# Gated attention mixing and gated SiLU feed-forward block over four batches

A Trainium2 kernel in raw Bass, and a series of changes to it. Each change is traced through the code, then its result is given.

The kernel processes B = 4 batches in two phases, with one program per engine and semaphores counted across batches as the only ordering between them. In the first phase the tensor engine projects the context, forms scores in the four `sc` banks, transposes the softmaxed tiles, and mixes `xT` with them into the two banks `slot[:, 1, 0]` and `slot[:, 1, 1]`. The scalar engine, or for `xT` the pool, writes the high float32r part of each operand and the vector engine or the pool writes the low remainder, so that two or three products stand in for one float32 matmul. Meanwhile the twelve weight pieces pass through `wraw`: the scalar engine copies each into `Whi`, and `weights_check` counts elements that were not exact, writing its flags back over `wraw`. The second phase runs the feed-forward units and adds the low weight part only if that count is not zero.

## The inputs

The reference program's inputs, by name, type and shape:

~~~text
x: float32 [4, 512, 512]
ctx_1024: float32 [4, 512, 256]
g_xattn: float32 [1]
g_ffn: float32 [1]
L0_xattn_Wq: float32 [128, 256]
L0_xattn_bq: float32 [128]
L0_xattn_Wk: float32 [128, 256]
L0_xattn_bk: float32 [128]
L0_ffn_gate_w: float32 [1408, 512]
L0_ffn_up_w: float32 [1408, 512]
L0_ffn_down_w: float32 [512, 1408]
L0_ffn_gate_s: float32 [1408]
L0_ffn_up_s: float32 [1408]
L0_ffn_down_s: float32 [512]
~~~

## The kernel

This version passes the check below.

~~~python
import concourse.bass as bass
from concourse import mybir
from concourse.alu_op_type import AluOpType as ALU
from contextlib import ExitStack
P = 128
B, S, C, D, F = 4, 512, 256, 128, 1408
T = S // P
CT = C // P
NU = F // P
NP = 3 * T
EPS = 1e-5
HI, LO = 0, 1
Q, K = 0, 1
GATE, UP, DOWN = 0, 1, 2
W3 = 3
WARM_UP = 18
DMA = 16
EVENTS = [("unit", 1), ("unit", 2), ("unit", 3), ("unit", 4), ("unit", 5), ("turn", (0, 1)),
          ("unit", 6), ("turn", (2,)), ("unit", 7), ("turn", (3,)), ("unit", 8), ("unit", 9), ("unit", 10),
          ("unit", NU)]
LAST_EVENTS = [e for e in EVENTS if e[0] == "unit" and e[1] < NU]
NE = len(EVENTS)
NTURN = sum(e[0] == "turn" for e in EVENTS)
STATS_AFTER, NORM_AFTER = 2, 4
def flamingo_kernel(nc, x, xT, ctxT, wqk, bqk, gates, w3, scales, down_s, out):
    f32, f32r, i32 = mybir.dt.float32, mybir.dt.float32r, mybir.dt.int32
    ACT = mybir.ActivationFunctionType
    AX = mybir.AxisListType
    ds = bass.ds
    x_rows = x.rearrange("b (t p) n -> b p t n", p=P)
    out_rows = out.rearrange("b (t p) n -> b p t n", p=P)
    xT_rows = xT.rearrange("b (k p) l -> b p k l", p=P)
    ctxT_rows = ctxT.rearrange("b (c p) s -> b p c s", p=P)
    with ExitStack() as stack:
        def sb(name, shape, dt=f32):
            return stack.enter_context(nc.sbuf_tensor(name, shape, dt))
        def sem(name):
            return stack.enter_context(nc.semaphore(name))
        X = sb("X", [P, B * T, S])
        Whi = sb("Whi", [P, W3, T * F], f32r)
        wraw = sb("wraw", [P, W3, F])
        actT = sb("actT", [P, 2, 2, T, S], f32r)
        mixT = sb("mixT", [P, 2, T, S], f32r)
        work = sb("work", [P, T, S])
        xraw = sb("xraw", [P, T, S])
        craw = sb("craw", [P, CT, S])
        csp = sb("csp", [P, 2, CT, S], f32r)
        qks = sb("qks", [P, 2, 2, S], f32r)
        wqs = sb("wqs", [P, 2, 2, CT, D], f32r)
        dsb = sb("dsb", [P, S])
        ident = sb("ident", [P, P])
        ones = sb("ones", [P, 1])
        half = sb("half", [P, T])
        zero = sb("zero", [P, 1])
        start = sb("start", [P, 2])
        epst = sb("epst", [P, T])
        bias = sb("bias", [P, 2])
        g2 = sb("g2", [P, 2])
        tg = sb("tg", [P, 2])
        usc = sb("usc", [P, 2, NU])
        st = sb("st", [P, T, 6])
        mv = sb("mv", [P, T, 2])
        ve = sb("ve", [P, T])
        rs = sb("rs", [P, T])
        ms = sb("ms", [P, T])
        s1 = sb("s1", [P, B * T])
        nb = sb("nb", [P, B * T])
        nmax = sb("nmax", [P, T])
        rsum = sb("rsum", [P, T])
        rinv = sb("rinv", [P, T])
        odd = sb("odd", [P, NP])
        oddp = sb("oddp", [P, 1])
        flag = sb("flag", [1, 1], i32)
        wqraw = work[:, 0, :]
        hid = work[:, 2:4, :]
        scaled = [work[:, 0, :], work[:, 1, :], wraw[:, 0, F - S:F], wraw[:, 1, F - S:F]]
        Whi_flat = Whi[:, :, :].rearrange("p m f -> p (m f)")
        wlo_gu = csp[:, :, :, :].rearrange("p a c s -> p (a c s)")
        wlo_dn = qks[:, :, :, :].rearrange("p a c s -> p (a c s)")
        actf = actT[:, :, :, :, :].rearrange("p e a k s -> p (e a k s)")
        Xf = X[:, :, :].rearrange("p t n -> p (t n)")
        def fl(ap):
            return ap.bitcast(f32)
        sc = stack.enter_context(nc.psum_tensor("sc", [P, T, S], f32))
        slot = stack.enter_context(nc.psum_tensor("slot", [P, 2, 2, S], f32))
        ctx_in, wqk_in, small_in, xt_in, x_in, const_in = (sem(n) for n in (
            "ctx_in", "wqk_in", "small_in", "xt_in", "x_in", "const_in"))
        w_in = [sem(f"w_in{n}") for n in range(W3)]
        ident_set, ident_ready = sem("ident_set"), sem("ident_ready")
        wqk_hi, wqk_lo, ctx_hi, ctx_lo = sem("wqk_hi"), sem("wqk_lo"), sem("ctx_hi"), sem("ctx_lo")
        proj_done, qk_hi, qk_lo = sem("proj_done"), sem("qk_hi"), sem("qk_lo")
        score_done, max_ready, exp_done, inv_ready, attn_ready = (sem(n) for n in (
            "score_done", "max_ready", "exp_done", "inv_ready", "attn_ready"))
        turned, turned_hi, turned_lo = sem("turned"), sem("turned_hi"), sem("turned_lo")
        xt_hi, xt_lo = sem("xt_hi"), sem("xt_lo")
        stats_raw, stats_ready, pool_step, scale_ready, tanh_ready = (sem(n) for n in (
            "stats_raw", "stats_ready", "pool_step", "scale_ready", "tanh_ready"))
        xt_scaled, const_set = sem("xt_scaled"), sem("const_set")
        x1_added, mix_scaled, shifted, mix_done, mix_free = sem("x1_added"), sem("mix_scaled"), sem("shifted"), sem("mix_done"), sem("mix_free")
        w_hi, w_checked, odd_summed, odd_total, flag_ready, dsb_ready = (sem(n) for n in (
            "w_hi", "w_checked", "odd_summed", "odd_total", "flag_ready", "dsb_ready"))
        stats2_raw, stats2_ready, rstd2_ready, normed = (sem(n) for n in (
            "stats2_raw", "stats2_ready", "rstd2_ready", "normed"))
        slot_ready, slot_free, silu_done, hid_hi, hid_lo, down_done = (sem(n) for n in (
            "slot_ready", "slot_free", "silu_done", "hid_hi", "hid_lo", "down_done"))
        out_free, bank_done, y_ready, y_last, y_out = (sem(n) for n in ("out_free", "bank_done", "y_ready", "y_last", "y_out"))
        raw_in, wlo_gu_ready, wlo_dn_ready = sem("raw_in"), sem("wlo_gu_ready"), sem("wlo_dn_ready")
        block = stack.enter_context(nc.Block())
        def by_weights(eng, program):
            eng.wait_ge(flag_ready, 1)
            some = eng.value_load(flag[0:1, 0:1], min_val=0, max_val=1)
            with eng.If(some > 0):
                program(True)
            with eng.Else():
                program(False)
        def events(b, last):
            for j, (kind, what) in enumerate(LAST_EVENTS if last else EVENTS):
                yield kind, what, b * NE + 1 + j, (1 + j) % 2
        @block.sync
        def _(sp):
            def load_piece(j, n):
                sp.dma_start(wraw[:, n, :], w3[ds(W3 * j + n, 1)].rearrange("o p f -> (o p) f")).then_inc(w_in[n], DMA)
            sp.dma_start(wqraw.rearrange("p (m c d) -> p m c d", m=2, c=CT),
                         wqk.rearrange("m (c p) d -> p m c d", p=P)).then_inc(wqk_in, DMA)
            sp.dma_start(craw[:, :, :], ctxT_rows[0]).then_inc(ctx_in, DMA)
            sp.dma_start(bias[:, :], bqk).then_inc(small_in, DMA)
            sp.dma_start(g2[:, :], gates.partition_broadcast(P)).then_inc(small_in, DMA)
            def load_context(b):
                sp.wait_ge(ctx_lo, b)
                sp.dma_start(craw[:, :, :], ctxT_rows[ds(b, 1)].rearrange("o p c s -> (o p) c s")).then_inc(ctx_in, DMA)
            def load_x(b):
                sp.wait_ge(x_in, b * DMA)
                sp.dma_start(Xf[:, ds(b * (T * S), T * S)].rearrange("p (t n) -> p t n", n=S),
                             x_rows[ds(b, 1)].rearrange("o p t n -> (o p) t n")).then_inc(x_in, DMA)
            def loads(b, more):
                if more:
                    load_context(b + 2)
                sp.wait_ge(xt_lo, (b + 1) * T)
                sp.dma_start(xraw[:, :, :], xT_rows[ds(b + 1, 1)].rearrange("o p k l -> (o p) k l")).then_inc(xt_in, DMA)
                for n in range(W3):
                    sp.wait_ge(w_checked, b * W3 + n + 1)
                    load_piece(b + 1, n)
                    if n == 0 and more:
                        load_x(b + 2)
            sp.dma_start(xraw[:, :, :], xT_rows[0]).then_inc(xt_in, DMA)
            load_context(1)
            sp.dma_start(X[:, 0:T, :], x_rows[0]).then_inc(x_in, DMA)
            load_piece(0, 0)
            sp.dma_start(usc[:, :, :].rearrange("p a u -> p (a u)"), scales).then_inc(const_in, DMA)
            sp.dma_start(dsb[:, :], down_s.partition_broadcast(P)).then_inc(const_in, DMA)
            load_piece(0, 1)
            load_piece(0, 2)
            load_x(1)
            with sp.Fori(0, B - 2) as b:
                loads(b, True)
            loads(B - 2, False)
            def phase_b(general):
                def raw_weights(b, i):
                    u, c = b * NU + i, (i % NU) * P
                    if not isinstance(b, int) or u > 0:
                        sp.wait_ge(wlo_dn_ready, u)
                    for m in (GATE, UP):
                        sp.dma_start(wraw[:, m, 0:T * P].rearrange("p (k c) -> p k c", c=P),
                                     w3[m * T:(m + 1) * T, :, c:c + P].rearrange("k p c -> p k c")).then_inc(raw_in, DMA)
                    for q in range(T):
                        at = (i % NU) * S + q * P
                        sp.dma_start(wraw[:, DOWN, q * P:(q + 1) * P],
                                     w3[DOWN * T + at // F, :, at % F:at % F + P]).then_inc(raw_in, DMA)
                def batch(b, last):
                    if general:
                        for kind, i, _, _ in events(b, last):
                            if kind == "unit":
                                raw_weights(b, i)
                    if not last:
                        sp.wait_ge(y_ready, (b + 1) * T)
                        sp.dma_start(out_rows[ds(b, 1)].rearrange("o p t n -> (o p) t n"),
                                     Xf[:, ds(b * (T * S), T * S)].rearrange("p (t n) -> p t n", n=S)).then_inc(y_out, DMA)
                    else:
                        for t, done, count in ((0, y_ready, b * T + 1), (1, y_last, 1), (2, y_ready, b * T + 2), (3, y_last, 2)):
                            sp.wait_ge(done, count)
                            sp.dma_start(out_rows[b][:, t, :], X[:, b * T + t, :]).then_inc(y_out, DMA)
                if general:
                    raw_weights(0, 0)
                with sp.Fori(0, B - 1) as b:
                    batch(b, False)
                batch(B - 1, True)
                sp.wait_ge(y_out, (B - 1 + T) * DMA)
            by_weights(sp, phase_b)
        @block.tensor
        def _(pe):
            MM = nc.tensor.matmul
            def project(b):
                pe.wait_ge(ctx_hi, b + 1)
                for m in (Q, K):
                    steps = [(wp, cp, c) for wp, cp in ((HI, HI), (LO, HI), (HI, LO)) for c in range(CT)]
                    for n, (wp, cp, c) in enumerate(steps):
                        if m == Q and n == 2 * CT:
                            pe.wait_ge(ctx_lo, b + 1)
                        last = MM(slot[:, 0, m, :], wqs[:, wp, m, c, :], csp[:, cp, c, :],
                                  start=(n == 0), stop=(n == len(steps) - 1))
                    last.then_inc(proj_done, 1)
            def scores(b):
                pe.wait_ge(qk_lo, 2 * b + 2)
                for t in range(T):
                    for n, (qp, kp) in enumerate(((HI, HI), (LO, HI), (HI, LO))):
                        last = MM(sc[:, t, :], qks[:, qp, Q, t * P:(t + 1) * P], qks[:, kp, K, :],
                                  start=(n == 0), stop=(n == 2))
                    last.then_inc(score_done, 1)
            def turn(bank, src, k):
                for t in range(T):
                    last = nc.tensor.transpose(bank[:, t * P:(t + 1) * P], src[:, t, k * P:(k + 1) * P], ident[:, :])
                return last
            def turn_attention(b):
                pe.wait_ge(attn_ready, (b + 1) * T)
                for k in range(T):
                    last = turn(sc[:, k, :], work, k)
                    if k % 2:
                        last.then_inc(turned, 1)
            def mix(b, t):
                pe.wait_ge(mix_free, b * T + t + 1)
                pe.wait_ge(xt_lo, b * T + t + 1)
                steps = ([(k, xp, HI) for k in range(T) for xp in (HI, LO)] + [(k, HI, LO) for k in range(T)])
                for n, (k, xp, ap) in enumerate(steps):
                    if t == 0 and k % 2 == 0 and xp == HI:
                        pe.wait_ge((turned_hi, turned_lo)[ap], 2 * b + k // 2 + 1)
                    last = MM(slot[:, 1, t % 2, :], actT[:, 0, xp, k, t * P:(t + 1) * P], mixT[:, ap, k, :],
                              start=(n == 0), stop=(n == len(steps) - 1))
                last.then_inc(mix_done, 1)
            pe.wait_ge(ident_ready, 2)
            for n in range(WARM_UP):
                MM(sc[:, 0, 0:P], ident[:, :], ident[:, :], start=True, stop=True)
            pe.wait_ge(wqk_lo, 1)
            project(0)
            scores(0)
            with pe.Fori(0, B - 1) as b:
                turn_attention(b)
                project(b + 1)
                mix(b, 0)
                scores(b + 1)
                for t in range(1, T):
                    mix(b, t)
            turn_attention(B - 1)
            mix(B - 1, 0)
            mix(B - 1, 1)
            mix(B - 1, 2)
            mix(B - 1, 3)
            pe.wait_ge(normed, T)
            for k in range(T):
                last = turn(sc[:, k, :], xraw, k)
                if k % 2:
                    last.then_inc(turned, 1)
            pe.wait_ge(odd_summed, 1)
            MM(slot[0:1, 0, 0, 0:1], oddp[:, 0:1], ones[:, 0:1], start=True, stop=True).then_inc(odd_total, 1)
            def phase_b(general):
                parts = ((HI, HI), (HI, LO), (LO, HI))[:3 if general else 2]
                def gate_up(b, i, s, first=False):
                    c, buf = (i % NU) * P, (b + 1 + i // NU) % 2
                    if general:
                        pe.wait_ge(wlo_gu_ready, b * NU + i + 1)
                    steps = [(m, k, n) for m in (GATE, UP) for k in range(T) for n in range(len(parts))]
                    if first:
                        steps.sort(key=lambda step: (step[2], step[1]))
                    for m, k, n in steps:
                        wp, ap = parts[n]
                        if first and m == GATE and k % 2 == 0 and n < 2:
                            if ap == HI:
                                pe.wait_ge(turned_hi, 2 * B + k // 2 + 1)
                            else:
                                pe.wait_ge(out_free, k + 2)
                        w = Whi[:, m, k * F + c:k * F + c + P] if wp == HI else wlo_gu[:, (m * T + k) * P:(m * T + k + 1) * P]
                        last = MM(slot[:, s, m, :], w, actf[:, ds(buf * (2 * T * S) + (ap * T + k) * S, S)],
                                  start=(k == 0 and n == 0), stop=(k == T - 1 and n == len(parts) - 1))
                    last.then_inc(slot_ready, 1)
                def down(b, i, high_first):
                    by_tile = [(t, n) for t in range(T) for n in range(len(parts))]
                    pe.wait_ge(hid_hi if high_first else hid_lo, b * NU + i + 1)
                    if general:
                        pe.wait_ge(wlo_dn_ready, b * NU + i + 1)
                    for step, (t, n) in enumerate(sorted(by_tile, key=lambda tn: tn[1] > 0) if high_first else by_tile):
                        if i == 0 and n == 0:
                            pe.wait_ge(out_free, b * T + t + 1)
                        if high_first and step == T:
                            pe.wait_ge(hid_lo, b * NU + i + 1)
                        wp, hp = parts[n]
                        w = Whi[:, DOWN, i * S:(i + 1) * S] if wp == HI else wlo_dn[:, 0:S]
                        last = MM(sc[:, t, :], mixT[:, hp, i % T, t * P:(t + 1) * P], w,
                                  start=(i == 0 and n == 0), stop=(i == NU - 1 and n == len(parts) - 1))
                        if i == NU - 1 and n == len(parts) - 1:
                            last.then_inc(bank_done, 1)
                    if i < NU - 1:
                        last.then_inc(down_done, 1)
                def batch(b, last):
                    late = last and not general
                    for kind, what, e, s in events(b, last):
                        pe.wait_ge(slot_free, e + 1)
                        if kind == "unit":
                            gate_up(b, what, s)
                            if not (late and what == NU - 2):
                                for i in range(what - (2 if late and what == NU - 1 else 1), what):
                                    down(b, i, False)
                        else:
                            for n, k in enumerate(what):
                                if k == 0:
                                    pe.wait_ge(normed, (b + 2) * T)
                                turned_now = turn(slot[:, s, n, :], xraw, k)
                            turned_now.then_inc(slot_ready, 1)
                    if last:
                        down(b, NU - 1, True)
                gate_up(0, 0, 0, first=True)
                pe.wait_ge(mix_scaled, 2)
                with pe.Fori(0, B - 1) as b:
                    batch(b, False)
                batch(B - 1, True)
            by_weights(pe, phase_b)
        @block.scalar
        def _(act):
            A = nc.scalar.activation
            def context_hi(b):
                act.wait_ge(ctx_in, (b + 1) * DMA)
                if not isinstance(b, int) or b > 0:
                    act.wait_ge(proj_done, 2 * b)
                A(csp[:, HI, :, :], craw[:, :, :], ACT.Copy).then_inc(ctx_hi, 1)
            def project_hi(b):
                for m in (Q, K):
                    act.wait_ge(proj_done, 2 * b + m + 1)
                    A(qks[:, HI, m, :], slot[:, 0, m, :], ACT.Identity, bias=bias[:, m:m + 1]).then_inc(qk_hi, 1)
            def exp(b):
                for t in range(T):
                    act.wait_ge(max_ready, b * T + t + 1)
                    A(work[:, t, :], sc[:, t, :], ACT.Exp, bias=nmax[:, t:t + 1],
                      accum_out=rsum[:, t:t + 1]).then_inc(exp_done, 1)
            def softmax(b):
                exp(b)
                for t in range(T):
                    act.wait_ge(inv_ready, 2 * b + t // 2 + 1)
                    A(work[:, t, :], work[:, t, :], ACT.Copy, scale=rinv[:, t:t + 1]).then_inc(attn_ready, 1)
            def turned_hi_half(b, h, dst):
                act.wait_ge(turned, 2 * b + h + 1)
                A(dst[:, 2 * h:2 * h + 2, :], sc[:, 2 * h:2 * h + 2, :], ACT.Copy).then_inc(turned_hi, 1)
            def shift(b, tiles):
                act.wait_ge(scale_ready, b + 1)
                for t in tiles:
                    row = Xf[:, ds(b * (T * S) + t * S, S)]
                    A(row, row, ACT.Identity, bias=nb[:, ds(b * T + t, 1)]).then_inc(shifted, 1)
            def weights_hi(j, n):
                act.wait_ge(w_in[n], (j + 1) * DMA)
                A(Whi_flat[:, ds((j * W3 + n) * F, F)], wraw[:, n, :], ACT.Copy).then_inc(w_hi, 1)
            act.wait_ge(wqk_in, DMA)
            A(wqs[:, HI, :, :, :].rearrange("p m c d -> p (m c d)"), wqraw, ACT.Copy).then_inc(wqk_hi, 1)
            context_hi(0)
            act.wait_ge(small_in, 2 * DMA)
            A(tg[:, :], g2[:, :], ACT.Tanh).then_inc(tanh_ready, 1)
            project_hi(0)
            context_hi(1)
            exp(0)
            weights_hi(0, 0)
            def attend(b, more, more2):
                for h in range(2):
                    turned_hi_half(b, h, mixT[:, HI])
                if more:
                    project_hi(b + 1)
                shift(b, (0, 1))
                if more2:
                    context_hi(b + 2)
                weights_hi(b, 1)
                if more:
                    shift(b, (2, 3))
                    softmax(b + 1)
                weights_hi(b, 2)
                if more:
                    weights_hi(b + 1, 0)
            with act.Fori(0, B - 2) as b:
                attend(b, True, True)
            attend(B - 2, True, False)
            attend(B - 1, False, False)
            def scaled_mix(t):
                act.wait_ge(mix_done, (B - 1) * T + t + 1)
                A(work[:, t - 2, :], slot[:, 1, t % 2, :], ACT.Identity, bias=nb[:, (B - 1) * T + t:(B - 1) * T + t + 1],
                  scale=s1[:, (B - 1) * T + t:(B - 1) * T + t + 1]).then_inc(mix_scaled, 1)
            scaled_mix(2)
            scaled_mix(3)
            for h in range(2):
                turned_hi_half(B, h, actT[:, 1, HI])
            def phase_b(general):
                def unit(b, i, e, s):
                    act.wait_ge(slot_ready, e + 1)
                    A(craw[:, s, :], slot[:, s, GATE, :], ACT.Silu, scale=usc[:, GATE, i % NU:i % NU + 1]).then_inc(silu_done, 1)
                    act.wait_ge(slot_free, e + 3)
                    A(mixT[:, HI, (i % NU) % T, :], hid[:, s, :], ACT.Copy).then_inc(hid_hi, 1)
                def batch(b, last):
                    for kind, what, e, s in events(b, last):
                        if kind == "unit":
                            unit(b, what, e, s)
                        else:
                            act.wait_ge(slot_ready, e + 1)
                            A(actf[:, ds((b % 2) * (2 * T * S) + (HI * T + what[0]) * S, len(what) * S)],
                              slot[:, s, 0:len(what), :].rearrange("p k s -> p (k s)"), ACT.Copy).then_inc(turned_hi, 1)
                unit(0, 0, 0, 0)
                with act.Fori(0, B - 1) as b:
                    batch(b, False)
                batch(B - 1, True)
            by_weights(act, phase_b)
        @block.vector
        def _(dve):
            V = nc.vector
            def project_lo(b):
                for m in (Q, K):
                    dve.wait_ge(qk_hi, 2 * b + m + 1)
                    V.scalar_tensor_tensor(out=qks[:, LO, m, :], in0=slot[:, 0, m, :], scalar=bias[:, m:m + 1],
                                           in1=fl(qks[:, HI, m, :]), op0=ALU.add, op1=ALU.subtract).then_inc(qk_lo, 1)
            def row_stats(b, tiles, raw):
                for t in tiles:
                    V.bn_stats(st[:, t, :], Xf[:, ds(b * (T * S) + t * S, S)]).then_inc(raw, 1)
            def mean_variance(ready):
                for t in range(T):
                    last = V.bn_aggr(mv[:, t, :], st[:, t, :])
                last.then_inc(ready, 1)
            def softmax_max(b, n):
                for t in range(0, T, n):
                    dve.wait_ge(score_done, b * T + t + n)
                    V.tensor_reduce(nmax[:, t:t + n], sc[:, t:t + n, :], AX.X, ALU.max, negate=True).then_inc(max_ready, n)
            def inverse_sums(b, h):
                dve.wait_ge(exp_done, b * T + 2 * h + 2)
                V.reciprocal(rinv[:, 2 * h:2 * h + 2], rsum[:, 2 * h:2 * h + 2]).then_inc(inv_ready, 1)
            def turned_lo_half(b, h, dst, done, n):
                dve.wait_ge(turned_hi, 2 * b + h + 1)
                V.tensor_tensor(dst[:, LO, 2 * h:2 * h + 2, :], sc[:, 2 * h:2 * h + 2, :],
                                fl(dst[:, HI, 2 * h:2 * h + 2, :]), ALU.subtract).then_inc(done, n)
            def x1(b, t):
                dve.wait_ge(mix_done, b * T + t + 1)
                dve.wait_ge(shifted, b * T + t + 1)
                row = Xf[:, ds(b * (T * S) + t * S, S)]
                V.scalar_tensor_tensor(out=row, in0=slot[:, 1, t % 2, :], scalar=s1[:, ds(b * T + t, 1)],
                                       in1=row, op0=ALU.mult, op1=ALU.add).then_inc(mix_free, 1)
            def weights_check(j, n):
                dve.wait_ge(w_hi, j * W3 + n + 1)
                V.scalar_tensor_tensor(out=wraw[:, n, :], in0=wraw[:, n, :], scalar=1.0,
                                       in1=fl(Whi_flat[:, ds((j * W3 + n) * F, F)]), op0=ALU.mult, op1=ALU.not_equal,
                                       accum_out=odd[:, ds(j * W3 + n, 1)]).then_inc(w_checked, 1)
            def norm(b):
                dve.wait_ge(rstd2_ready, b + 1)
                for t in range(T):
                    V.tensor_scalar(xraw[:, t, :], Xf[:, ds(b * (T * S) + t * S, S)], mv[:, t, 0:1], rs[:, t:t + 1],
                                    ALU.subtract, ALU.mult).then_inc(normed, 1)
            dve.wait_ge(wqk_hi, 1)
            V.tensor_tensor(wqs[:, LO, :, :, :].rearrange("p m c d -> p (m c d)"), wqraw,
                            fl(wqs[:, HI, :, :, :].rearrange("p m c d -> p (m c d)")), ALU.subtract).then_inc(wqk_lo, 1)
            dve.wait_ge(ctx_hi, 1)
            V.tensor_tensor(csp[:, LO, :, :], craw[:, :, :], fl(csp[:, HI, :, :]), ALU.subtract).then_inc(ctx_lo, 1)
            project_lo(0)
            softmax_max(0, 1)
            for h in range(2):
                inverse_sums(0, h)
                dve.wait_ge(inv_ready, h + 1)
                for t in (2 * h, 2 * h + 1):
                    V.tensor_scalar(work[:, t, :], work[:, t, :], rinv[:, t:t + 1], None, ALU.mult).then_inc(attn_ready, 1)
            dve.wait_ge(x_in, DMA)
            row_stats(0, range(T), stats_raw)
            dve.wait_ge(stats_raw, T)
            mean_variance(stats_ready)
            def attend(b):
                for h in range(2):
                    turned_lo_half(b, h, mixT, turned_lo, 1)
                project_lo(b + 1)
                weights_check(b, 0)
                dve.wait_ge(x_in, (b + 2) * DMA)
                dve.wait_ge(scale_ready, b + 1)
                row_stats(b + 1, (0,), stats_raw)
                x1(b, 0)
                row_stats(b + 1, (1,), stats_raw)
                softmax_max(b + 1, 2)
                row_stats(b + 1, (2,), stats_raw)
                inverse_sums(b + 1, 0)
                row_stats(b + 1, (3,), stats_raw)
                inverse_sums(b + 1, 1)
                dve.wait_ge(stats_raw, (b + 2) * T)
                x1(b, 1)
                mean_variance(stats_ready)
                weights_check(b, 1)
                x1(b, 2)
                weights_check(b, 2)
                x1(b, 3)
            with dve.Fori(0, B - 1) as b:
                attend(b)
            for h in range(2):
                turned_lo_half(B - 1, h, mixT, turned_lo, 1)
            weights_check(B - 1, 0)
            x1(B - 1, 0)
            dve.wait_ge(scale_ready, B)
            row_stats(0, range(T), stats2_raw)
            dve.wait_ge(stats2_raw, T)
            mean_variance(stats2_ready)
            x1(B - 1, 1)
            weights_check(B - 1, 1)
            dve.wait_ge(xt_lo, B * T)
            norm(0)
            weights_check(B - 1, 2)
            dve.wait_ge(w_checked, NP)
            V.reduce_sum(oddp[:, :], odd[:, :], AX.X).then_inc(odd_summed, 1)
            turned_lo_half(B, 0, actT[:, 1], out_free, 2)
            dve.wait_ge(odd_total, 1)
            V.tensor_scalar(flag[:, :], slot[0:1, 0, 0, 0:1], 0.0, None, ALU.is_gt).then_inc(flag_ready, 1)
            turned_lo_half(B, 1, actT[:, 1], out_free, 2)
            dve.wait_ge(const_in, 2 * DMA)
            V.tensor_scalar(dsb[:, :], dsb[:, :], tg[:, 1:2], None, ALU.mult).then_inc(dsb_ready, 1)
            def phase_b(general):
                def unit(b, i, e, s):
                    if not (isinstance(b, int) and b == 0 and i == 0):
                        dve.wait_ge(hid_lo, b * NU + i)
                    dve.wait_ge(silu_done, b * NU + i + 1)
                    V.scalar_tensor_tensor(out=hid[:, s, :], in0=slot[:, s, UP, :], scalar=usc[:, UP, i % NU:i % NU + 1],
                                           in1=craw[:, s, :], op0=ALU.mult, op1=ALU.mult).then_inc(slot_free, 1)
                    dve.wait_ge(hid_hi, b * NU + i + 1)
                    V.tensor_tensor(mixT[:, LO, (i % NU) % T, :], hid[:, s, :], fl(mixT[:, HI, (i % NU) % T, :]),
                                    ALU.subtract).then_inc(hid_lo, 1)
                def batch(b, last):
                    turns = 0
                    for kind, what, e, s in events(b, last):
                        if kind == "unit":
                            if what == STATS_AFTER + 1 and not last:
                                dve.wait_ge(stats2_raw, (b + 2) * T)
                            unit(b, what, e, s)
                            if what == STATS_AFTER and not last:
                                row_stats(b + 1, range(T), stats2_raw)
                            if what == STATS_AFTER + 1 and not last:
                                mean_variance(stats2_ready)
                            if what == NORM_AFTER and not last:
                                norm(b + 1)
                        else:
                            turns += 1
                            dve.wait_ge(turned_hi, 2 * (B + 1) + b * NTURN + turns)
                            at, n = (b % 2) * (2 * T * S), len(what) * S
                            V.tensor_tensor(actf[:, ds(at + (LO * T + what[0]) * S, n)],
                                            slot[:, s, 0:len(what), :].rearrange("p k s -> p (k s)"),
                                            fl(actf[:, ds(at + (HI * T + what[0]) * S, n)]), ALU.subtract).then_inc(slot_free, 1)
                    if not last:
                        for t in range(T):
                            dve.wait_ge(bank_done, b * T + t + 1)
                            V.tensor_tensor(scaled[t], sc[:, t, :], dsb[:, :], ALU.mult).then_inc(out_free, 1)
                    else:
                        dve.wait_ge(y_ready, b * T)
                        for n, t in enumerate((0, 2, 1, 3)):
                            dve.wait_ge(bank_done, b * T + t + 1)
                            V.tensor_tensor(scaled[t], sc[:, t, :], dsb[:, :], ALU.mult).then_inc(out_free, 1)
                            if t % 2:
                                dve.wait_ge(out_free, (b + 1) * T + n + 1)
                                V.tensor_tensor(X[:, b * T + t, :], X[:, b * T + t, :], scaled[t], ALU.add).then_inc(y_last, 1)
                unit(0, 0, 0, 0)
                dve.wait_ge(dsb_ready, 1)
                dve.wait_ge(x1_added, 2)
                with dve.Fori(0, B - 1) as b:
                    batch(b, False)
                batch(B - 1, True)
            by_weights(dve, phase_b)
        @block.gpsimd
        def _(pool):
            G = nc.gpsimd
            G.memset(half[:, :], -0.5)
            G.memset(zero[:, :], 0.0).then_inc(const_set, 1)
            G.memset(epst[:, :], EPS).then_inc(const_set, 1)
            G.memset(ones[:, :], 1.0).then_inc(ident_ready, 1)
            G.memset(start[:, 0:1], 0.0).then_inc(mix_free, 2)
            G.memset(start[:, 1:2], 0.0).then_inc(slot_free, 2)
            G.memset(ident[:, :], 1.0).then_inc(ident_set, 1)
            pool.wait_ge(ident_set, 1)
            G.affine_select(out=ident[:, :], in_=ident[:, :], compare_op=ALU.is_equal, fill=0.0, base=0,
                            pattern=[[-1, P]], channel_multiplier=1).then_inc(ident_ready, 1)
            def split_x(b, t):
                cols = slice(t * P, (t + 1) * P)
                G.tensor_tensor(actT[:, 0, HI, :, cols], xraw[:, :, cols],
                                zero[:, 0:1].unsqueeze(1).to_broadcast([P, T, P]), ALU.add).then_inc(xt_hi, 1)
                pool.wait_ge(xt_hi, b * T + t + 1)
                G.tensor_tensor(actT[:, 0, LO, :, cols], xraw[:, :, cols], fl(actT[:, 0, HI, :, cols]),
                                ALU.subtract).then_inc(xt_lo, 1)
            def context_lo(b):
                pool.wait_ge(ctx_hi, b + 1)
                G.tensor_tensor(csp[:, LO, :, :], craw[:, :, :], fl(csp[:, HI, :, :]), ALU.subtract).then_inc(ctx_lo, 1)
            def rstd(step):
                G.tensor_tensor(ve[:, :], mv[:, :, 1], epst[:, :], ALU.add).then_inc(pool_step, 1)
                pool.wait_ge(pool_step, step)
                return G.tensor_tensor(rs[:, :], ve[:, :], half[:, :], ALU.pow)
            def scale_x(b):
                pool.wait_ge(stats_ready, b + 1)
                rstd(2 * b + 1).then_inc(pool_step, 1)
                G.tensor_scalar(ms[:, :], mv[:, :, 0], -1.0, None, ALU.mult)
                pool.wait_ge(pool_step, 2 * b + 2)
                G.tensor_tensor(s1[:, ds(b * T, T)], rs[:, :], tg[:, 0:1].to_broadcast([P, T]), ALU.mult).then_inc(xt_scaled, 1)
                pool.wait_ge(xt_scaled, b + 1)
                G.tensor_tensor(nb[:, ds(b * T, T)], ms[:, :], s1[:, ds(b * T, T)], ALU.mult).then_inc(scale_ready, 1)
            pool.wait_ge(const_set, 2)
            pool.wait_ge(xt_in, DMA)
            split_x(0, 0)
            split_x(0, 1)
            context_lo(1)
            split_x(0, 2)
            split_x(0, 3)
            pool.wait_ge(tanh_ready, 1)
            scale_x(0)
            def attend(b, more2):
                pool.wait_ge(xt_in, (b + 2) * DMA)
                for t in range(T):
                    pool.wait_ge(mix_done, b * T + t + 1)
                    split_x(b + 1, t)
                    if t == 0:
                        if more2:
                            context_lo(b + 2)
                        scale_x(b + 1)
            with pool.Fori(0, B - 2) as b:
                attend(b, True)
            attend(B - 2, False)
            def rstd2(b):
                pool.wait_ge(stats2_ready, b + 1)
                rstd(2 * B + b + 1).then_inc(rstd2_ready, 1)
            rstd2(0)
            for t in (2, 3):
                pool.wait_ge(mix_scaled, t - 1)
                row = X[:, (B - 1) * T + t, :]
                G.tensor_tensor(row, row, work[:, t - 2, :], ALU.add).then_inc(x1_added, 1)
            def phase_b(general):
                def low_weights(b, i):
                    u, c = b * NU + i, (i % NU) * P
                    pool.wait_ge(raw_in, (u + 1) * (2 + T) * DMA)
                    if not isinstance(b, int) or u > 0:
                        pool.wait_ge(silu_done, u)
                    for m in (GATE, UP):
                        last = G.tensor_tensor(wlo_gu[:, m * T * P:(m + 1) * T * P].rearrange("p (k c) -> p k c", c=P),
                                               wraw[:, m, 0:T * P].rearrange("p (k c) -> p k c", c=P),
                                               fl(Whi[:, m, :]).rearrange("p (k f) -> p k f", f=F)[:, :, c:c + P], ALU.subtract)
                    last.then_inc(wlo_gu_ready, 1)
                    if i == NU:
                        pool.wait_ge(bank_done, (b + 1) * T)
                    elif i > 0:
                        pool.wait_ge(down_done, b * (NU - 1) + i)
                    G.tensor_tensor(wlo_dn[:, 0:S], wraw[:, DOWN, 0:S], fl(Whi[:, DOWN, (i % NU) * S:(i % NU + 1) * S]),
                                    ALU.subtract).then_inc(wlo_dn_ready, 1)
                def batch(b, last):
                    for kind, what, e, s in events(b, last):
                        if kind == "unit":
                            if general:
                                low_weights(b, what)
                            if what == STATS_AFTER + 2 and not last:
                                rstd2(b + 1)
                    for n, t in enumerate((0, 2) if last else range(T)):
                        pool.wait_ge(out_free, (b + 1) * T + n + 1)
                        row = Xf[:, ds(b * (T * S) + t * S, S)]
                        G.tensor_tensor(row, row, scaled[t], ALU.add).then_inc(y_ready, 1)
                if general:
                    low_weights(0, 0)
                with pool.Fori(0, B - 1) as b:
                    batch(b, False)
                batch(B - 1, True)
            by_weights(pool, phase_b)
def kernel(**inputs):
    import numpy as np
    import concourse.bacc as bacc
    from concourse.bass_utils import run_bass_kernel_spmd
    a = {k: np.asarray(v) for k, v in inputs.items()}
    def rows(w, tiles):
        return w.reshape(tiles, P, -1).transpose(1, 0, 2).reshape(P, -1)
    arrays = {
        "x": a["x"],
        "xT": a["x"].transpose(0, 2, 1),
        "ctxT": a["ctx_1024"].transpose(0, 2, 1),
        "wqk": np.stack([a["L0_xattn_Wq"].T, a["L0_xattn_Wk"].T]),
        "bqk": np.stack([a["L0_xattn_bq"], a["L0_xattn_bk"]], axis=1),
        "gates": np.concatenate([a["g_xattn"], a["g_ffn"]]),
        "w3": np.concatenate([rows(a[f"L0_ffn_{w}_w"].T, n).reshape(P, T, F).transpose(1, 0, 2)
                              for w, n in (("gate", T), ("up", T), ("down", NU))]),
        "scales": np.concatenate([a["L0_ffn_gate_s"].reshape(NU, P).T, a["L0_ffn_up_s"].reshape(NU, P).T], axis=1),
        "down_s": a["L0_ffn_down_s"],
    }
    arrays = {k: np.ascontiguousarray(v) for k, v in arrays.items()}
    nc = bacc.Bacc("TRN2", target_bir_lowering=False, num_devices=1)
    args = [nc.dram_tensor(k, v.shape, mybir.dt.from_np(v.dtype), kind="ExternalInput").ap() for k, v in arrays.items()]
    out = nc.dram_tensor("out", (B, S, S), mybir.dt.float32, kind="ExternalOutput").ap()
    flamingo_kernel(nc, *args, out)
    return run_bass_kernel_spmd(nc, [arrays], core_ids=[0]).results[0]["out"]
~~~

## The check

Each version is built for the chip and then run in the instruction-level simulator with its race detector on. The run must end, and the outputs must be finite and agree with the reference within bounds. A version can fail by a data race (a PSUM bank conflict among them), a semaphore race, a deadlock, NaN or inf, wrong values, a read of memory that it has not written, or a refusal by the build. The simulator fills memory that was never written with NaN and refuses most reads of bytes that still belong to an earlier tile.

## Change 1, to the kernel above

~~~diff
--- before.py
+++ after.py
@@ -96,7 +96,7 @@
         stats_raw, stats_ready, pool_step, scale_ready, tanh_ready = (sem(n) for n in (
             "stats_raw", "stats_ready", "pool_step", "scale_ready", "tanh_ready"))
         xt_scaled, const_set = sem("xt_scaled"), sem("const_set")
-        x1_added, mix_scaled, shifted, mix_done, mix_free = sem("x1_added"), sem("mix_scaled"), sem("shifted"), sem("mix_done"), sem("mix_free")
+        x1_added, shifted, mix_done, mix_free = sem("x1_added"), sem("shifted"), sem("mix_done"), sem("mix_free")
         w_hi, w_checked, odd_summed, odd_total, flag_ready, dsb_ready = (sem(n) for n in (
             "w_hi", "w_checked", "odd_summed", "odd_total", "flag_ready", "dsb_ready"))
         stats2_raw, stats2_ready, rstd2_ready, normed = (sem(n) for n in (
@@ -307,7 +307,7 @@
                     if last:
                         down(b, NU - 1, True)
                 gate_up(0, 0, 0, first=True)
-                pe.wait_ge(mix_scaled, 2)
+                pe.wait_ge(mix_free, B * T + 2)
                 with pe.Fori(0, B - 1) as b:
                     batch(b, False)
                 batch(B - 1, True)
@@ -320,8 +320,8 @@
                 if not isinstance(b, int) or b > 0:
                     act.wait_ge(proj_done, 2 * b)
                 A(csp[:, HI, :, :], craw[:, :, :], ACT.Copy).then_inc(ctx_hi, 1)
-            def project_hi(b):
-                for m in (Q, K):
+            def project_hi(b, which):
+                for m in which:
                     act.wait_ge(proj_done, 2 * b + m + 1)
                     A(qks[:, HI, m, :], slot[:, 0, m, :], ACT.Identity, bias=bias[:, m:m + 1]).then_inc(qk_hi, 1)
             def exp(b):
@@ -350,16 +350,19 @@
             context_hi(0)
             act.wait_ge(small_in, 2 * DMA)
             A(tg[:, :], g2[:, :], ACT.Tanh).then_inc(tanh_ready, 1)
-            project_hi(0)
+            project_hi(0, (Q, K))
             context_hi(1)
             exp(0)
             weights_hi(0, 0)
             def attend(b, more, more2):
                 for h in range(2):
                     turned_hi_half(b, h, mixT[:, HI])
+                shift(b, (0,))
                 if more:
-                    project_hi(b + 1)
-                shift(b, (0, 1))
+                    project_hi(b + 1, (Q,))
+                shift(b, (1,))
+                if more:
+                    project_hi(b + 1, (K,))
                 if more2:
                     context_hi(b + 2)
                 weights_hi(b, 1)
@@ -376,7 +379,7 @@
             def scaled_mix(t):
                 act.wait_ge(mix_done, (B - 1) * T + t + 1)
                 A(work[:, t - 2, :], slot[:, 1, t % 2, :], ACT.Identity, bias=nb[:, (B - 1) * T + t:(B - 1) * T + t + 1],
-                  scale=s1[:, (B - 1) * T + t:(B - 1) * T + t + 1]).then_inc(mix_scaled, 1)
+                  scale=s1[:, (B - 1) * T + t:(B - 1) * T + t + 1]).then_inc(mix_free, 1)
             scaled_mix(2)
             scaled_mix(3)
             for h in range(2):
@@ -458,11 +461,11 @@
             row_stats(0, range(T), stats_raw)
             dve.wait_ge(stats_raw, T)
             mean_variance(stats_ready)
+            weights_check(0, 0)
             def attend(b):
                 for h in range(2):
                     turned_lo_half(b, h, mixT, turned_lo, 1)
                 project_lo(b + 1)
-                weights_check(b, 0)
                 dve.wait_ge(x_in, (b + 2) * DMA)
                 dve.wait_ge(scale_ready, b + 1)
                 row_stats(b + 1, (0,), stats_raw)
@@ -480,8 +483,10 @@
                 x1(b, 2)
                 weights_check(b, 2)
                 x1(b, 3)
-            with dve.Fori(0, B - 1) as b:
+            with dve.Fori(0, B - 2) as b:
                 attend(b)
+                weights_check(b + 1, 0)
+            attend(B - 2)
             for h in range(2):
                 turned_lo_half(B - 1, h, mixT, turned_lo, 1)
             weights_check(B - 1, 0)
@@ -613,7 +618,7 @@
                 rstd(2 * B + b + 1).then_inc(rstd2_ready, 1)
             rstd2(0)
             for t in (2, 3):
-                pool.wait_ge(mix_scaled, t - 1)
+                pool.wait_ge(mix_free, (B - 1) * T + t + 1 + 2)
                 row = X[:, (B - 1) * T + t, :]
                 G.tensor_tensor(row, row, work[:, t - 2, :], ALU.add).then_inc(x1_added, 1)
             def phase_b(general):
~~~

The change drops mix_scaled so that scaled_mix counts on mix_free, splits project_hi around the shift calls, and runs weights_check for piece 0 one batch ahead. Two things are to be checked: whether mix_free at the count mix(B - 1, 3) waits for implies that x1(B - 1, 1) has read slot[:, 1, 1], and whether weights_check runs once per piece in the order the w_checked waits assume.

`mix(B - 1, 3)` waits for `mix_free` at `b * T + t + 1` = 16 and then overwrites `slot[:, 1, 1]`. The pool's memset of `start[:, 0:1]` gives 2, `x1` in three `attend` calls gives 12, and `x1(B - 1, 0)` and `x1(B - 1, 1)` give 1 each. Now `scaled_mix(2)` also adds 1. It waits only for `mix_done` at 15, raised by `mix(B - 1, 2)`, which needs `mix_free` at 15: 2 + 12 + `x1(B - 1, 0)`.

Before `x1(B - 1, 1)` the vector engine still runs `row_stats` and `mean_variance(stats2_ready)`, and no scalar wait covers that `x1`. So 15 plus `scaled_mix(2)` also makes 16, and no line orders this increment after the tensor engine's wait. The wait can pass while `slot[:, 1, 1]` is unread, and the `start` matmul then destroys it.

`weights_check` runs on (0, 0), (0, 1), (0, 2), (1, 0) and so on to (3, 2): twelve pieces, once each, ascending. The `w_checked` waits hold; the semaphore race is on `mix_free`.

Verdict: it fails with a semaphore race.

Result: the version failed with a semaphore race.

~~~text
SemaphoreRace: Activation (I-2803) increments semaphore 138:mix_free from 16 to 17 and is not ordered after PE (I-651)'s wait for it >= 16, which can be met by DVE (I-3432) (incremented it to 16) and also by this update: on hardware the wait may pass after either.
~~~

## Change 2, to the kernel above

~~~diff
--- before.py
+++ after.py
@@ -480,8 +480,10 @@
                 x1(b, 2)
                 weights_check(b, 2)
                 x1(b, 3)
-            with dve.Fori(0, B - 1) as b:
+            with dve.Fori(0, B - 2) as b:
                 attend(b)
+                weights_check(b + 1, 0)
+            attend(B - 2)
             for h in range(2):
                 turned_lo_half(B - 1, h, mixT, turned_lo, 1)
             weights_check(B - 1, 0)
@@ -613,7 +615,7 @@
                 rstd(2 * B + b + 1).then_inc(rstd2_ready, 1)
             rstd2(0)
             for t in (2, 3):
-                pool.wait_ge(mix_scaled, t - 1)
+                pool.wait_ge(mix_free, (B - 1) * T + t + 1 + 2)
                 row = X[:, (B - 1) * T + t, :]
                 G.tensor_tensor(row, row, work[:, t - 2, :], ALU.add).then_inc(x1_added, 1)
             def phase_b(general):
~~~

The change adds weights_check(b + 1, 0) after attend(b) in a shortened vector loop, peels attend(B - 2), and makes the pool's residual adds wait on mix_free instead of mix_scaled. Two things are to be checked: whether each piece in wraw is checked exactly once so that w_checked and odd stay right, and whether mix_free reaches the counts that the pool now waits for.

`attend(b)` still contains `weights_check(b, 0)`. Trip 0 of the loop therefore ends with `weights_check(1, 0)`, and trip 1 runs `weights_check(1, 0)` again. The check writes its `ALU.not_equal` flags to `out=wraw[:, n, :]`, so the repeat reads what the first one wrote. Between them the vector engine waits for `turned_hi` at 3 and 4 and `qk_hi` at 5 and 6. Those reach back, through the `mix_free` wait of `mix(0, 3)`, to `x1(0, 1)`, which precedes the first check. `w_hi` at 4 was already met, and the loop never waits for `w_checked`. The read of `wraw` is unordered after the write.

A chip is harmed too: flags can be compared with `Whi`, and the repeat raises `w_checked` to 5, which releases `load_piece(2, 1)` before piece (1, 1) is checked.

`mix_free` ends at 2 + 12 + 2 = 16, but the pool waits for 17 and 18. That second fault parks the pool only after `rstd2(0)`, which needs `stats2_ready` from vector code after the loop, so the data race comes first.

Verdict: it fails with a data race.

Result: the version failed with a data race.

~~~text
RaceCondition: Single-core race (core 0)
READ(wraw) without proper synchronization with prior op WRITE(wraw) which is DVE instruction #46, but this READ is only synchronized with DVE instructions through #37.
Prior Instruction I-3366 : DVE TensorScalarPtr out=[dt.float32@wraw_set:[[4224, 128], [1, 1408]], dt.float32@odd_set:R[DVE_tmp_3364][[12, 128], [1, 1]]] in=[dt.float32@wraw_set:[[4224, 128], [1, 1408]], 1, dt.float32@Whi_set:R[DVE_tmp_3371][[16896, 128], [1, 1408]]] op0=AluOpType.mult reverse0=False op1=AluOpType.not_equal reverse1=False apply_transpose=False is_tensor_scalar_addr=False is_scalar_tensor_tensor=True is_tensor_tensor_scan=False negate_second_output=False  update:S[w_checked]++1
[cut]
~~~

## Change 3, to the kernel above

~~~diff
--- before.py
+++ after.py
@@ -376,7 +376,7 @@
             def scaled_mix(t):
                 act.wait_ge(mix_done, (B - 1) * T + t + 1)
                 A(work[:, t - 2, :], slot[:, 1, t % 2, :], ACT.Identity, bias=nb[:, (B - 1) * T + t:(B - 1) * T + t + 1],
-                  scale=s1[:, (B - 1) * T + t:(B - 1) * T + t + 1]).then_inc(mix_scaled, 1)
+                  scale=s1[:, (B - 1) * T + t:(B - 1) * T + t + 1]).then_inc(mix_free, 1)
             scaled_mix(2)
             scaled_mix(3)
             for h in range(2):
~~~

The change makes scaled_mix increment mix_free instead of mix_scaled when it has written its tile of work. Two things are to be checked: whether the mix_scaled waits on the tensor and pool engines still have increments that satisfy them, and whether every mix_free count that mix waits for still implies that its bank of slot has been read.

`mix_scaled` was raised only in `scaled_mix`, once for tile 2 and once for tile 3. Now nothing raises it, while the pool waits for 1 and 2 and the tensor engine for 2 after `gate_up(0, 0, 0, first=True)`. These waits can never be met. They only park their engines, though, and nothing that leads to `scaled_mix(2)` depends on them, so its increment comes before any standstill.

`mix(B - 1, 3)` waits for `mix_free` at 16 before overwriting `slot[:, 1, 1]`. The pool's initial 2, 12 from the three vector `attend` calls and 1 from `x1(B - 1, 0)` make 15, which lets `mix(B - 1, 2)` run and raise `mix_done` to 15. That is all `scaled_mix(2)` waits for, and it can now add the sixteenth count. `x1(B - 1, 1)`, the intended sixteenth, stands behind `row_stats` and `mean_variance(stats2_ready)`.

Either increment can meet the wait, and neither excludes the other. Tile 3 can start writing `slot[:, 1, 1]` before `x1(B - 1, 1)` has read tile 1 there: a semaphore race on `mix_free`.

Verdict: it fails with a semaphore race.

Result: the version failed with a semaphore race.

~~~text
SemaphoreRace: Activation (I-2800) increments semaphore 139:mix_free from 16 to 17 and is not ordered after PE (I-651)'s wait for it >= 16, which can be met by DVE (I-3380) (incremented it to 16) and also by this update: on hardware the wait may pass after either.
~~~

## Change 4, to the kernel above

~~~diff
--- before.py
+++ after.py
@@ -96,7 +96,7 @@
         stats_raw, stats_ready, pool_step, scale_ready, tanh_ready = (sem(n) for n in (
             "stats_raw", "stats_ready", "pool_step", "scale_ready", "tanh_ready"))
         xt_scaled, const_set = sem("xt_scaled"), sem("const_set")
-        x1_added, mix_scaled, shifted, mix_done, mix_free = sem("x1_added"), sem("mix_scaled"), sem("shifted"), sem("mix_done"), sem("mix_free")
+        x1_added, shifted, mix_done, mix_free = sem("x1_added"), sem("shifted"), sem("mix_done"), sem("mix_free")
         w_hi, w_checked, odd_summed, odd_total, flag_ready, dsb_ready = (sem(n) for n in (
             "w_hi", "w_checked", "odd_summed", "odd_total", "flag_ready", "dsb_ready"))
         stats2_raw, stats2_ready, rstd2_ready, normed = (sem(n) for n in (
@@ -307,7 +307,7 @@
                     if last:
                         down(b, NU - 1, True)
                 gate_up(0, 0, 0, first=True)
-                pe.wait_ge(mix_scaled, 2)
+                pe.wait_ge(mix_free, B * T + 2)
                 with pe.Fori(0, B - 1) as b:
                     batch(b, False)
                 batch(B - 1, True)
@@ -320,8 +320,8 @@
                 if not isinstance(b, int) or b > 0:
                     act.wait_ge(proj_done, 2 * b)
                 A(csp[:, HI, :, :], craw[:, :, :], ACT.Copy).then_inc(ctx_hi, 1)
-            def project_hi(b):
-                for m in (Q, K):
+            def project_hi(b, which):
+                for m in which:
                     act.wait_ge(proj_done, 2 * b + m + 1)
                     A(qks[:, HI, m, :], slot[:, 0, m, :], ACT.Identity, bias=bias[:, m:m + 1]).then_inc(qk_hi, 1)
             def exp(b):
@@ -350,16 +350,19 @@
             context_hi(0)
             act.wait_ge(small_in, 2 * DMA)
             A(tg[:, :], g2[:, :], ACT.Tanh).then_inc(tanh_ready, 1)
-            project_hi(0)
+            project_hi(0, (Q, K))
             context_hi(1)
             exp(0)
             weights_hi(0, 0)
             def attend(b, more, more2):
                 for h in range(2):
                     turned_hi_half(b, h, mixT[:, HI])
+                shift(b, (0,))
                 if more:
-                    project_hi(b + 1)
-                shift(b, (0, 1))
+                    project_hi(b + 1, (Q,))
+                shift(b, (1,))
+                if more:
+                    project_hi(b + 1, (K,))
                 if more2:
                     context_hi(b + 2)
                 weights_hi(b, 1)
@@ -376,7 +379,7 @@
             def scaled_mix(t):
                 act.wait_ge(mix_done, (B - 1) * T + t + 1)
                 A(work[:, t - 2, :], slot[:, 1, t % 2, :], ACT.Identity, bias=nb[:, (B - 1) * T + t:(B - 1) * T + t + 1],
-                  scale=s1[:, (B - 1) * T + t:(B - 1) * T + t + 1]).then_inc(mix_scaled, 1)
+                  scale=s1[:, (B - 1) * T + t:(B - 1) * T + t + 1]).then_inc(mix_free, 1)
             scaled_mix(2)
             scaled_mix(3)
             for h in range(2):
@@ -480,8 +483,10 @@
                 x1(b, 2)
                 weights_check(b, 2)
                 x1(b, 3)
-            with dve.Fori(0, B - 1) as b:
+            with dve.Fori(0, B - 2) as b:
                 attend(b)
+                weights_check(b + 1, 0)
+            attend(B - 2)
             for h in range(2):
                 turned_lo_half(B - 1, h, mixT, turned_lo, 1)
             weights_check(B - 1, 0)
@@ -613,7 +618,7 @@
                 rstd(2 * B + b + 1).then_inc(rstd2_ready, 1)
             rstd2(0)
             for t in (2, 3):
-                pool.wait_ge(mix_scaled, t - 1)
+                pool.wait_ge(mix_free, (B - 1) * T + t + 1 + 2)
                 row = X[:, (B - 1) * T + t, :]
                 G.tensor_tensor(row, row, work[:, t - 2, :], ALU.add).then_inc(x1_added, 1)
             def phase_b(general):
~~~

The change replaces mix_scaled by mix_free, splits project_hi around the shift calls, and adds weights_check(b + 1, 0) after attend(b) in a shortened vector loop. Two things are to be checked: whether each piece in wraw is checked exactly once before load_piece replaces it, and whether the mix_free count before mix(B - 1, 3) implies that x1(B - 1, 1) has read slot[:, 1, 1].

`weights_check(b, 0)` remains inside `attend(b)`, and the loop adds `weights_check(b + 1, 0)` behind it. Piece (1, 0) is checked at the end of trip 0 and again in trip 1; piece (2, 0) likewise, the second time in the peeled `attend(B - 2)`. Each check replaces `wraw[:, 0, :]` by comparison flags, which the repeat takes as weights. Before that repeat, `project_lo(2)` waits for `qk_hi`, which now follows `shift(1, (0,))` and so `scale_ready` at 2. That reaches back to `mean_variance(stats_ready)` in `attend(0)`, still ahead of the first `weights_check(1, 0)`. No vector wait in the loop names `w_checked`. The repeat's read of `wraw` is unordered after the first check's write, and on a chip it could count flags against `Whi`.

At `mix(B - 1, 3)` a second fault waits: `mix_free` reaches 16 either by `x1(B - 1, 1)` or by 15 plus `scaled_mix(2)`, so the read of `slot[:, 1, 1]` is not implied. `scaled_mix(2)` follows `mix(B - 1, 2)`, which needs every `x1` of the vector loop, so the data race in trip 1 is met first.

Verdict: it fails with a data race.

Result: the version failed with a data race.

~~~text
RaceCondition: Single-core race (core 0)
READ(wraw) without proper synchronization with prior op WRITE(wraw) which is DVE instruction #46, but this READ is only synchronized with DVE instructions through #41.
Prior Instruction I-3369 : DVE TensorScalarPtr out=[dt.float32@wraw_set:[[4224, 128], [1, 1408]], dt.float32@odd_set:R[DVE_tmp_3367][[12, 128], [1, 1]]] in=[dt.float32@wraw_set:[[4224, 128], [1, 1408]], 1, dt.float32@Whi_set:R[DVE_tmp_3374][[16896, 128], [1, 1408]]] op0=AluOpType.mult reverse0=False op1=AluOpType.not_equal reverse1=False apply_transpose=False is_tensor_scalar_addr=False is_scalar_tensor_tensor=True is_tensor_tensor_scan=False negate_second_output=False  update:S[w_checked]++1
[cut]
~~~

## Change 5, to the kernel above

~~~diff
--- before.py
+++ after.py
@@ -219,19 +219,17 @@
             def mix(b, t):
                 pe.wait_ge(mix_free, b * T + t + 1)
                 pe.wait_ge(xt_lo, b * T + t + 1)
-                steps = ([(k, xp, HI) for k in range(T) for xp in (HI, LO)] + [(k, HI, LO) for k in range(T)])
+                steps = [(k, xp, ap) for k in range(T) for xp, ap in ((HI, HI), (LO, HI), (HI, LO))]
                 for n, (k, xp, ap) in enumerate(steps):
-                    if t == 0 and k % 2 == 0 and xp == HI:
-                        pe.wait_ge((turned_hi, turned_lo)[ap], 2 * b + k // 2 + 1)
+                    if t == 0 and n % 6 == 0:
+                        pe.wait_ge(turned_lo, 2 * b + k // 2 + 1)
                     last = MM(slot[:, 1, t % 2, :], actT[:, 0, xp, k, t * P:(t + 1) * P], mixT[:, ap, k, :],
                               start=(n == 0), stop=(n == len(steps) - 1))
                 last.then_inc(mix_done, 1)
-            pe.wait_ge(ident_ready, 2)
-            for n in range(WARM_UP):
-                MM(sc[:, 0, 0:P], ident[:, :], ident[:, :], start=True, stop=True)
             pe.wait_ge(wqk_lo, 1)
             project(0)
             scores(0)
+            pe.wait_ge(ident_ready, 2)
             with pe.Fori(0, B - 1) as b:
                 turn_attention(b)
                 project(b + 1)
~~~

The change groups the three products of each k together in mix, replaces its turned_hi and turned_lo waits by turned_lo alone, and removes the warm-up matmuls, moving the ident_ready wait after scores(0). Two things are to be checked: whether each turned_lo wait covers both parts of the mixT half read after it, and whether the ident_ready wait precedes every tensor-engine read of ident and ones.

`turned_lo_half(b, h, mixT, turned_lo, 1)` first waits for `turned_hi` at `2 * b + h + 1`, raised once the scalar engine has written the HI tiles 2h and 2h + 1. It then writes the LO tiles and brings `turned_lo` to `2 * b + h + 1`. In `mix`, twelve steps run three per `k`, so `n % 6 == 0` holds at `n` = 0, `k` = 0 and at `n` = 6, `k` = 2. Tile 0 therefore waits for `2 * b + 1` before `k` = 0, 1 and for `2 * b + 2` before `k` = 2, 3. Each wait covers both parts of the half read next, and tiles 1 to 3 stand behind both waits. `scores(b + 1)` also stands behind them, when both readers of `sc` are finished.

The pool raises `ident_ready` once for `ones` and once for the `affine_select` into `ident`. `project(0)` reads `wqs` and `csp`, and `scores(0)` reads `qks`. `ident` is first read in `turn_attention(0)` and `ones` after the loop, both behind the wait for 2. The removed matmuls raised no semaphore, and `scores(0)` opens `sc[:, 0, :]` with `start`.

Verdict: it passes the check.

Result: the version passed the check.

## Change 6, to the kernel above

~~~diff
--- before.py
+++ after.py
@@ -13,7 +13,7 @@
 Q, K = 0, 1
 GATE, UP, DOWN = 0, 1, 2
 W3 = 3
-WARM_UP = 18
+WARM_UP = 10
 DMA = 16
 EVENTS = [("unit", 1), ("unit", 2), ("unit", 3), ("unit", 4), ("unit", 5), ("turn", (0, 1)),
           ("unit", 6), ("turn", (2,)), ("unit", 7), ("turn", (3,)), ("unit", 8), ("unit", 9), ("unit", 10),
@@ -200,12 +200,14 @@
                                   start=(n == 0), stop=(n == len(steps) - 1))
                     last.then_inc(proj_done, 1)
             def scores(b):
+                pe.wait_ge(qk_hi, 2 * b + 2)
+                for t in range(T):
+                    MM(sc[:, t, :], qks[:, HI, Q, t * P:(t + 1) * P], qks[:, HI, K, :], start=True, stop=False)
                 pe.wait_ge(qk_lo, 2 * b + 2)
                 for t in range(T):
-                    for n, (qp, kp) in enumerate(((HI, HI), (LO, HI), (HI, LO))):
-                        last = MM(sc[:, t, :], qks[:, qp, Q, t * P:(t + 1) * P], qks[:, kp, K, :],
-                                  start=(n == 0), stop=(n == 2))
-                    last.then_inc(score_done, 1)
+                    MM(sc[:, t, :], qks[:, LO, Q, t * P:(t + 1) * P], qks[:, HI, K, :], start=False, stop=False)
+                    MM(sc[:, t, :], qks[:, HI, Q, t * P:(t + 1) * P], qks[:, LO, K, :],
+                       start=False, stop=True).then_inc(score_done, 1)
             def turn(bank, src, k):
                 for t in range(T):
                     last = nc.tensor.transpose(bank[:, t * P:(t + 1) * P], src[:, t, k * P:(k + 1) * P], ident[:, :])
~~~

The change shortens the warm-up to ten matmuls and makes scores issue the high-by-high products of all four tiles after qk_hi, adding the correction products after qk_lo. Two things are to be checked: whether all earlier readers of the sc banks are finished when the qk_hi wait passes, and whether each bank's partial sum survives until its later matmuls accumulate onto it and raise score_done.

`scores(b + 1)` follows `mix(b, 0)`, which waits for `turned_lo` at `2 * b + 1` and `2 * b + 2`. `turned_lo_half` raises those after reading two `sc` banks each, and it starts only after `turned_hi_half` has read the same banks. The earlier readers, `softmax_max` and `exp`, precede `attn_ready`, for which `turn_attention(b)` waited. All four banks are free before the `qk_hi` wait is reached. For batch 0 only the warm-up has touched `sc`, and nothing reads or counts its matmuls. `qk_hi` at `2 * b + 2` means that both HI operands are written.

Each `sc[:, t, :]` is 512 float32 values, one 2 KiB bank. The Trainium skill's page "PSUM — Partial Sum Buffer" states that `first_mm` clears bits only in the bank it writes, so the four `start=True` matmuls leave one another's bits alone. No other matmul is issued before the corrections. Those use `start=False` and add onto the set bits, LO by HI and then HI by LO. The last product of each bank raises `score_done`, four per batch, so every `softmax_max` wait is met by a complete sum.

Verdict: it passes the check.

Result: the version passed the check.
